# Rounded attention: row totals taken during the exponential, and the probability scaling shared between ScalarE and VectorE

A Trainium2 kernel in raw Bass, reviewed for correctness before it was run.

## The reference

~~~python
import numpy as np
import jax
import jax.numpy as jnp
def _softmax(x, axis=-1):
    return jax.nn.softmax(x, axis=axis)
def _gelu(x):
    return jax.nn.gelu(x, approximate=True)
def _silu(x):
    return jax.nn.silu(x)
def _sigmoid(x):
    return jax.nn.sigmoid(x)
def _layernorm(x, axis=-1, eps=1e-05):
    m = jnp.mean(x, axis=axis, keepdims=True)
    v = jnp.var(x, axis=axis, keepdims=True)
    return (x - m) / jnp.sqrt(v + eps)
def _scatter_add(tgt, idx, src, axis=0):
    return tgt.at[idx].add(src)
def _segment_sum(src, seg, n):
    return jax.ops.segment_sum(src, seg, n)
kernel_name = 'mk_sandwich_d2_jaxref_r8_08216d'
def setup_inputs(seed: int=0):
    np.random.seed(seed)
    _w = jnp.asarray
    def _L0_attn_setup():
        import jax, jax.numpy as jnp
        import numpy as np
        B, S, D = (2, 256, 256)
        H = 16
        HD = D // H
        key = jax.random.key(seed)
        k1, k2, k3, k4, k5 = jax.random.split(key, 5)
        x = jax.random.normal(k1, (B, S, D), dtype=jnp.bfloat16)
        W_qkv = (jax.random.normal(k2, (D, 3 * D), dtype=jnp.float32) * (1.0 / np.sqrt(D))).astype(jnp.bfloat16)
        b_qkv = (jax.random.normal(k3, (3 * D,), dtype=jnp.float32) * 0.02).astype(jnp.bfloat16)
        W_out = (jax.random.normal(k4, (D, D), dtype=jnp.float32) * (1.0 / np.sqrt(D))).astype(jnp.bfloat16)
        b_out = (jax.random.normal(k5, (D,), dtype=jnp.float32) * 0.02).astype(jnp.bfloat16)
        return {'x': x, 'W_qkv': W_qkv, 'b_qkv': b_qkv, 'W_out': W_out, 'b_out': b_out}
    _L0_attn_in = _L0_attn_setup()
    def _L0_ffn_setup():
        import jax, jax.numpy as jnp
        import numpy as np
        TOP_K = 4
        NUM_EXPERTS = 16
        key = jax.random.key(seed)
        ks = jax.random.split(key, 6)
        B, S, H, I, E = (2, 128, 256, 224, NUM_EXPERTS)
        return {'x': jax.random.normal(ks[0], (B, S, H), dtype=jnp.float32), 'router_w': jax.random.normal(ks[1], (E, H), dtype=jnp.float32) * 0.02, 'expert_bias': jnp.zeros((E,), dtype=jnp.float32), 'gate_proj': jax.random.normal(ks[2], (E, H, I), dtype=jnp.float32) * 0.02, 'up_proj': jax.random.normal(ks[3], (E, H, I), dtype=jnp.float32) * 0.02, 'down_proj': jax.random.normal(ks[4], (E, I, H), dtype=jnp.float32) * 0.02}
    _L0_ffn_in = _L0_ffn_setup()
    def _L1_attn_setup():
        import jax, jax.numpy as jnp
        import numpy as np
        B, S, D = (2, 256, 256)
        H = 32
        HD = D // H
        def _forgetting_attn(x, Wq, Wk, Wv, Wf, bf, Wo):
            b, s, _ = x.shape
            q = (x @ Wq.T).reshape(b, s, H, HD)
            k = (x @ Wk.T).reshape(b, s, H, HD)
            v = (x @ Wv.T).reshape(b, s, H, HD)
            f = jax.nn.log_sigmoid((x @ Wf.T + bf).astype(jnp.float32))
            c = jnp.cumsum(f, axis=1)
            scale = 1.0 / np.sqrt(HD)
            scores = jnp.einsum('bihd,bjhd->bhij', q, k) * scale
            scores = scores + (c[:, :, None, :] - c[:, None, :, :]).transpose(0, 3, 1, 2)
            causal = jnp.tril(jnp.ones((s, s), dtype=bool))
            scores = jnp.where(causal[None, None], scores, -jnp.inf)
            p = jax.nn.softmax(scores, axis=-1)
            o = jnp.einsum('bhij,bjhd->bihd', p, v).reshape(b, s, D)
            return o @ Wo.T
        key = jax.random.key(seed)
        ks = jax.random.split(key, 7)
        s = 1.0 / np.sqrt(D)
        return {'hidden_states': jax.random.normal(ks[0], (B, S, D), dtype=jnp.float32), 'Wq': jax.random.normal(ks[1], (D, D), dtype=jnp.float32) * s, 'Wk': jax.random.normal(ks[2], (D, D), dtype=jnp.float32) * s, 'Wv': jax.random.normal(ks[3], (D, D), dtype=jnp.float32) * s, 'Wf': jax.random.normal(ks[4], (H, D), dtype=jnp.float32) * s, 'bf': jax.random.normal(ks[5], (H,), dtype=jnp.float32) * 0.1, 'Wo': jax.random.normal(ks[6], (D, D), dtype=jnp.float32) * s}
    _L1_attn_in = _L1_attn_setup()
    def _L1_ffn_setup():
        import jax, jax.numpy as jnp
        import numpy as np
        HIDDEN = 256
        INTER = 1024
        B, S = (4, 128)
        def _qmatmul(x, w_int8, scale):
            y = jnp.einsum('bsh,ho->bso', x, w_int8.astype(x.dtype))
            return y * scale
        key = jax.random.key(seed)
        ks = jax.random.split(key, 7)
        x = jax.random.normal(ks[0], (B, S, HIDDEN), dtype=jnp.float32)
        w_gate = jax.random.randint(ks[1], (HIDDEN, INTER), -128, 128, dtype=jnp.int32).astype(jnp.int8)
        w_up = jax.random.randint(ks[2], (HIDDEN, INTER), -128, 128, dtype=jnp.int32).astype(jnp.int8)
        w_down = jax.random.randint(ks[3], (INTER, HIDDEN), -128, 128, dtype=jnp.int32).astype(jnp.int8)
        s_gate = jax.random.uniform(ks[4], (INTER,), dtype=jnp.float32) * 0.02 + 0.001
        s_up = jax.random.uniform(ks[5], (INTER,), dtype=jnp.float32) * 0.02 + 0.001
        s_down = jax.random.uniform(ks[6], (HIDDEN,), dtype=jnp.float32) * 0.02 + 0.001
        return {'x': x, 'w_gate': w_gate, 'w_up': w_up, 'w_down': w_down, 's_gate': s_gate, 's_up': s_up, 's_down': s_down}
    _L1_ffn_in = _L1_ffn_setup()
    _d = {'L0_attn_x': _L0_attn_in['x'], 'L0_attn_W_qkv': _L0_attn_in['W_qkv'], 'L0_attn_b_qkv': _L0_attn_in['b_qkv'], 'L0_attn_W_out': _L0_attn_in['W_out'], 'L0_attn_b_out': _L0_attn_in['b_out'], 'L0_ffn_router_w': _L0_ffn_in['router_w'], 'L0_ffn_expert_bias': _L0_ffn_in['expert_bias'], 'L0_ffn_gate_proj': _L0_ffn_in['gate_proj'], 'L0_ffn_up_proj': _L0_ffn_in['up_proj'], 'L0_ffn_down_proj': _L0_ffn_in['down_proj'], 'L1_attn_Wq': _L1_attn_in['Wq'], 'L1_attn_Wk': _L1_attn_in['Wk'], 'L1_attn_Wv': _L1_attn_in['Wv'], 'L1_attn_Wf': _L1_attn_in['Wf'], 'L1_attn_bf': _L1_attn_in['bf'], 'L1_attn_Wo': _L1_attn_in['Wo'], 'L1_ffn_w_gate': _L1_ffn_in['w_gate'], 'L1_ffn_w_up': _L1_ffn_in['w_up'], 'L1_ffn_w_down': _L1_ffn_in['w_down'], 'L1_ffn_s_gate': _L1_ffn_in['s_gate'], 'L1_ffn_s_up': _L1_ffn_in['s_up'], 'L1_ffn_s_down': _L1_ffn_in['s_down']}
    _x0 = _d['L0_attn_x']
    _d['L0_attn_x'] = jax.random.normal(jax.random.fold_in(jax.random.key(seed), 1), (2, 1024, 256), dtype=_x0.dtype)
    del _x0
    return _d
def reference(L0_attn_x, L0_attn_W_qkv, L0_attn_b_qkv, L0_attn_W_out, L0_attn_b_out, L0_ffn_router_w, L0_ffn_expert_bias, L0_ffn_gate_proj, L0_ffn_up_proj, L0_ffn_down_proj, L1_attn_Wq, L1_attn_Wk, L1_attn_Wv, L1_attn_Wf, L1_attn_bf, L1_attn_Wo, L1_ffn_w_gate, L1_ffn_w_up, L1_ffn_w_down, L1_ffn_s_gate, L1_ffn_s_up, L1_ffn_s_down):
    def _L0_attn_ref(x, W_qkv, b_qkv, W_out, b_out):
        import jax, jax.numpy as jnp
        import numpy as np
        B, S, D = (2, 256, 256)
        H = 16
        HD = D // H
        n_batch, n_tokens, _ = x.shape
        qkv = x @ W_qkv + b_qkv
        q, k, v = jnp.split(qkv, 3, axis=-1)
        q_h = q.reshape(n_batch, n_tokens, H, HD).transpose(0, 2, 1, 3)
        k_h = k.reshape(n_batch, n_tokens, H, HD).transpose(0, 2, 1, 3)
        v_h = v.reshape(n_batch, n_tokens, H, HD).transpose(0, 2, 1, 3)
        scale = jnp.asarray(np.sqrt(HD), dtype=x.dtype)
        coef = jnp.einsum('bhqd,bhkd->bhqk', q_h, k_h) / scale
        causal = jnp.tril(jnp.ones((n_tokens, n_tokens), dtype=bool))
        coef = jnp.where(causal[None, None], coef, jnp.asarray(-jnp.inf, dtype=coef.dtype))
        attn = jax.nn.softmax(coef, axis=-1)
        att_h = jnp.einsum('bhqk,bhkd->bhqd', attn, v_h)
        att = att_h.transpose(0, 2, 1, 3).reshape(n_batch, n_tokens, D)
        return att @ W_out + b_out
    def _L0_ffn_ref(x, router_w, expert_bias, gate_proj, up_proj, down_proj):
        import jax, jax.numpy as jnp
        import numpy as np
        TOP_K = 4
        NUM_EXPERTS = 16
        logits = jnp.einsum('bsh,eh->bse', x, router_w) + expert_bias
        scores = jax.nn.softmax(logits, axis=-1)
        top_w, top_idx = jax.lax.top_k(scores, TOP_K)
        top_w = top_w / jnp.sum(top_w, axis=-1, keepdims=True)
        g = jnp.einsum('bsh,khe->bske', x, gate_proj)
        u = jnp.einsum('bsh,khe->bske', x, up_proj)
        act = jax.nn.silu(g) * u
        out = jnp.einsum('bske,keh->bskh', act, down_proj)
        sel = jnp.take_along_axis(out, top_idx[..., None], axis=2)
        return jnp.sum(sel * top_w[..., None], axis=2)
    def _L1_attn_ref(hidden_states, Wq, Wk, Wv, Wf, bf, Wo):
        import jax, jax.numpy as jnp
        import numpy as np
        B, S, D = (2, 256, 256)
        H = 32
        HD = D // H
        def _forgetting_attn(x, Wq, Wk, Wv, Wf, bf, Wo):
            b, s, _ = x.shape
            q = (x @ Wq.T).reshape(b, s, H, HD)
            k = (x @ Wk.T).reshape(b, s, H, HD)
            v = (x @ Wv.T).reshape(b, s, H, HD)
            f = jax.nn.log_sigmoid((x @ Wf.T + bf).astype(jnp.float32))
            c = jnp.cumsum(f, axis=1)
            scale = 1.0 / np.sqrt(HD)
            scores = jnp.einsum('bihd,bjhd->bhij', q, k) * scale
            scores = scores + (c[:, :, None, :] - c[:, None, :, :]).transpose(0, 3, 1, 2)
            causal = jnp.tril(jnp.ones((s, s), dtype=bool))
            scores = jnp.where(causal[None, None], scores, -jnp.inf)
            p = jax.nn.softmax(scores, axis=-1)
            o = jnp.einsum('bhij,bjhd->bihd', p, v).reshape(b, s, D)
            return o @ Wo.T
        return _forgetting_attn(hidden_states, Wq, Wk, Wv, Wf, bf, Wo)
    def _L1_ffn_ref(x, w_gate, w_up, w_down, s_gate, s_up, s_down):
        import jax, jax.numpy as jnp
        import numpy as np
        HIDDEN = 256
        INTER = 1024
        B, S = (4, 128)
        def _qmatmul(x, w_int8, scale):
            y = jnp.einsum('bsh,ho->bso', x, w_int8.astype(x.dtype))
            return y * scale
        gate = jax.nn.silu(_qmatmul(x, w_gate, s_gate))
        up = _qmatmul(x, w_up, s_up)
        fuse = gate * up
        return _qmatmul(fuse, w_down, s_down)
    x = L0_attn_x
    x = x + _layernorm(_L0_attn_ref(_layernorm(x, axis=-1), L0_attn_W_qkv, L0_attn_b_qkv, L0_attn_W_out, L0_attn_b_out), axis=-1)
    x = x + _layernorm(_L0_ffn_ref(_layernorm(x, axis=-1), L0_ffn_router_w, L0_ffn_expert_bias, L0_ffn_gate_proj, L0_ffn_up_proj, L0_ffn_down_proj), axis=-1)
    x = x + _layernorm(_L1_attn_ref(_layernorm(x, axis=-1), L1_attn_Wq, L1_attn_Wk, L1_attn_Wv, L1_attn_Wf, L1_attn_bf, L1_attn_Wo), axis=-1)
    x = x + _layernorm(_L1_ffn_ref(_layernorm(x, axis=-1), L1_ffn_w_gate, L1_ffn_w_up, L1_ffn_w_down, L1_ffn_s_gate, L1_ffn_s_up, L1_ffn_s_down), axis=-1)
    return x
_drawn_inputs = setup_inputs
def setup_inputs(seed=0):
    import zlib
    import numpy as np
    out = dict(_drawn_inputs(seed))
    spreads = {'L0_ffn_expert_bias': (0.0, 0.1)}
    factors = {'L1_attn_bf': 2.934}
    for name, (base, spread) in spreads.items():
        noise = np.random.default_rng([zlib.crc32(name.encode()), seed]).standard_normal(out[name].shape)
        drawn = base * np.exp(spread * noise) if base else spread * noise
        out[name] = jnp.asarray(drawn.astype(out[name].dtype))
    for name, factor in factors.items():
        out[name] = (out[name] * factor).astype(out[name].dtype)
    return out
~~~

## The kernel before

This version passed the check below.

Parts that the change does not touch are left out, as marked.

~~~python
from contextlib import ExitStack
import concourse.bass as bass
from concourse import mybir
ALU = mybir.AluOpType
ACT = mybir.ActivationFunctionType
F32 = mybir.dt.float32
BF16 = mybir.dt.bfloat16
I8 = mybir.dt.int8
I32 = mybir.dt.int32
P = 128
B = 2
S = 1024
D = 256
T = B * S // P
TB = S // P
KC = D // P
EPS = 1e-5
E = 16
TOPK = 4
I0 = 224
IC = I0 // 2
I1 = 1024
FC = I1 // P
GT = 4
NG = T // GT
H1 = 32
MASKED = -1e30
TILES = 79
HI = 80
RIDE = 8
OUT = 4
CHOICES = TOPK * T
PER = 8
U32 = mybir.dt.uint32
class Core:
# ... lines 36 to 39 left out
    def sb(self, name, shape, dt):
        return self.ctx.enter_context(self.nc.sbuf_tensor(f"{self.tag}_{name}", shape, dt))
    def ps(self, name, shape, dt):
        return self.ctx.enter_context(self.nc.psum_tensor(f"{self.tag}_{name}", shape, dt))
    def sem(self, name):
        s = Core.semaphores.enter_context(self.nc.semaphore(f"{self.tag}_{name}"))
# ... lines 46 to 71 left out
class Norm:
# ... lines 73 to 92 left out
    def scales(self, dve):
# ... lines 94 to 102 left out
        dve.wait_ge(self.std_ready, 1)
        nc.vector.reciprocal(self.inv[:], self.std[:]).then_inc(self.chain, 1)
        dve.wait_ge(self.chain, 4)
        nc.vector.scalar_tensor_tensor(out=self.nmi[:], in0=self.mean[:], scalar=-1.0, in1=self.inv[:],
                                       op0=ALU.mult, op1=ALU.mult).then_inc(self.chain, 1)
        dve.wait_ge(self.chain, 5)
    def tile_on_act(self, act, t, x, out):
# ... lines 110 to 119 left out
    def tile(self, dve, t, x, out):
# ... lines 121 to 128 left out
        dve.wait_ge(self.less_done, t + 1)
        nc.vector.tensor_scalar(out, self.less[:, t % 2], self.inv[:, t:t + 1], None, ALU.mult).then_inc(self.normed, 1)
def normalise(nc, tag, x, xT=None, ident=None, dt=None, res=None, out=None):
    with ExitStack() as ctx:
# ... lines 133 to 153 left out
        def _(dve):
            if res is not None:
# ... lines 156 to 160 left out
                for t in range(T + 1):
                    if t < T:
                        if first.rounded:
                            first.tile(dve, t, y[:, t, :], yn[:, t, :])
# ... lines 165 to 175 left out
            if xT is not None:
                second.scales(dve)
                for t in range(T):
                    second.tile(dve, t, x[:, t, :], xn[:, t, :])
# ... lines 180 to 210 left out
def qkv0(nc, xT, w, b, bv, q_rows, k_rows, v_units):
    hd, heads = 16, 16
    with ExitStack() as ctx:
# ... lines 214 to 258 left out
        def _(act):
            for i in range(8 * KC):
                act.wait_ge(acc_ready, i + 1)
                if i >= 4:
                    act.wait_ge(qk_ready, i - 3)
                nc.scalar.mul(raw[:, i % 4, :], acc[:, i % 4, :], 0.25 if i // 4 < KC else 1.0).then_inc(raw_ready, 1)
            for t in range(T):
                act.wait_ge(v_acc, t + 1)
                if t >= 2:
                    act.wait_ge(v_ready, t - 1)
                nc.scalar.copy(vraw[:, t % 2, :], vacc[:, t % 2, 0:D]).then_inc(vraw_ready, 1)
        @block.vector
        def _(dve):
            dve.wait_ge(loaded, 48)
            nc.vector.tensor_scalar(bq[:, 0:KC], b_sb[:, 0:KC], 0.25, None, ALU.mult).then_inc(bias_ready, 1)
            nc.vector.tensor_copy(bq[:, KC:2 * KC], b_sb[:, KC:2 * KC]).then_inc(bias_ready, 1)
            dve.wait_ge(bias_ready, 2)
# ... lines 276 to 280 left out
            for t in range(T):
                dve.wait_ge(vraw_ready, t + 1)
                u0 = (t // TB) * (heads // 2)
                nc.vector.tensor_tensor(
                    out=v_units[:, u0:u0 + heads // 2, t % TB, :],
                    in0=vraw[:, t % 2, :].rearrange("p (u d) -> p u d", d=2 * hd),
                    in1=bv_sb[:, :].rearrange("p (u d) -> p u d", d=2 * hd), op=ALU.add).then_inc(v_ready, 1)
            dve.wait_ge(v_ready, T)
RING = 4
HW = 32
SLOTS = 3
SIDE = S // 2
ORDER = (1, 2, 5, 6, 7, 4, 3, 0)
POS = tuple(ORDER.index(qb) for qb in range(TB))
# ... lines 295 to 304 left out
CHUNKS = row_chunks()
NC = len(CHUNKS)
TURN = "turn"
def exp_groups():
    return [(kb, (h,)) for kb in range(TB // 2) for h in range(2)] + [(kb, (0, 1)) for kb in range(TB // 2, TB)]
GROUPS = exp_groups()
NGR = len(GROUPS)
GR = 6
VALUES = {1: (0,), 3: (1,), 5: (2,), 7: (3,), 9: (4, 5), 11: (6, 7)}
LATER = ((12, 13), (14, 15), (16, 17), (18, 19), (20, 21), (22, 23),
         (0, 1), (2,), (TURN, 3), (4, 5, 6), (7, 8, 9), (10, 11))
def row_entries(units):
    out = [(0, c) for c in range(NC // 2)]
    for u in range(-1, units):
        for slot in LATER:
            for what in slot:
                to = u + 1 if what == TURN or what >= NC // 2 else u + 2
                if to < units:
                    out.append((to, what))
    return out
def stairs():
    out = []
    for blk in range(TB):
        edges = (0, 32, 64, 96) if blk < 6 else (0, 43, 86)
        out += [(blk * P + lo, blk * P + hi, (blk + 1) * P) for lo, hi in zip(edges, edges[1:])]
    return out
STAIRS = len(stairs())
def items():
    out, at = [], 0
    for qb in range(TB):
        for h in range(2):
            out.append((qb, h, at))
            at += (qb + 1) * P
    return out, at
ITEMS, COLS = items()
NI = len(ITEMS)
TURNED = 8
LAG = 5
def rounded_attention(nc, units, hd, q_rows, k_rows, v_units, att, mask, ident_b, middle, gate, up, wparts):
    with ExitStack() as ctx:
        c = Core(nc, ctx, "a0")
        q_sb = c.sb("q", [P, 2, S], BF16)
        k_sb = c.sb("k", [P, 2, S], BF16)
        v_sb = c.sb("v", [P, 2, TB, 2 * hd], BF16)
        rows = c.sb("rows", [P, 2, COLS], BF16)
        unread = c.sb("unread", [P, 2, S], BF16)
        turned_sb = c.sb("turned_sb", [P, TURNED, TB, P], BF16)
        mx = c.sb("mx", [P, 2, NI], BF16)
        total = c.sb("total", [P, 2, NI], F32)
        totb = c.sb("totb", [P, 2, NI], BF16)
        inv = c.sb("inv", [P, 2, NI], F32)
        raw = c.sb("raw", [P, 2, KC, 2, I0], F32)
        rest = c.sb("rest", [P, KC, 2 * I0], F32)
        sc = c.ps("sc", [P, 3, 2, 512], F32)
        o = c.ps("o", [P, 2, 512], F32)
        split_done = c.sem("split_done")
        raw_loaded = (c.sem("raw_loaded0"), c.sem("raw_loaded1"))
        names = ("sc_ready", "maxed", "less_max", "exp_done", "summed", "inv_ready", "p_ready", "pv_done", "o_copied", "v_ready")
        (sc_ready, maxed, less_max, exp_done, summed, inv_ready, p_ready, pv_done, o_copied,
         v_ready) = (c.sem(n) for n in names)
        turned = [c.sem(f"turned{i}") for i in range(TURNED)]
        qk_loaded = (c.sem("qk_loaded0"), c.sem("qk_loaded1"))
        mid = middle(Core(nc, ctx, "mid"), sc, o, rows[:, (units - 2) % 2])
        block = ctx.enter_context(nc.Block())
        total_items = units * NI
        @block.sync
        def _(sp):
            def load(u):
                for h in range(2):
                    at = u * (2 * hd) + h * hd
                    sp.dma_start(q_sb[32 * h:32 * h + hd, u % 2], q_rows[at:at + hd, :]).then_inc(qk_loaded[u % 2], 16)
                    sp.dma_start(k_sb[32 * h:32 * h + hd, u % 2], k_rows[at:at + hd, :]).then_inc(qk_loaded[u % 2], 16)
            load(0)
            load(1)
            mid.load(sp)
            for u in range(units):
                if u + 2 < units:
                    sp.wait_ge(sc_ready, NI * (u + 1))
                    load(u + 2)
                for e, (qb, h, at) in enumerate(ITEMS):
                    n = NI * u + e
                    sp.wait_ge(p_ready, n + 1)
                    if n >= TURNED:
                        sp.wait_ge(pv_done, n - TURNED + 1)
                    sp.dma_start_transpose(turned_sb[:, n % TURNED, 0:qb + 1, :],
                                           rows[:, u % 2, at:at + (qb + 1) * P]).then_inc(turned[n % TURNED], 16)
            mid.store(sp)
        @block.tensor
        def _(pe):
            def scores(n):
                u, (qb, h, _) = n // NI, ITEMS[n % NI]
                if n % NI == 0:
                    pe.wait_ge(qk_loaded[u % 2], 64 * (u // 2 + 1))
                if n >= 3:
                    pe.wait_ge(maxed, n - 2)
                for lo in range(0, (qb + 1) * P, 512):
                    w = min(512, (qb + 1) * P - lo)
                    last = nc.tensor.matmul(sc[:, n % 3, lo // 512, 0:w],
                                            q_sb[32 * h:32 * h + hd, u % 2, qb * P:(qb + 1) * P],
                                            k_sb[32 * h:32 * h + hd, u % 2, lo:lo + w], start=True, stop=True)
                last.then_inc(sc_ready, 1)
            def values(n):
                u, (qb, h, _) = n // NI, ITEMS[n % NI]
                if n % NI == 0:
                    pe.wait_ge(v_ready, u + 1)
                    if u >= 2:
                        pe.wait_ge(o_copied, u - 1)
                pe.wait_ge(turned[n % TURNED], 16 * (n // TURNED + 1))
                for kb in range(qb + 1):
                    last = nc.tensor.matmul(o[:, u % 2, (2 * qb + h) * hd:(2 * qb + h + 1) * hd],
                                            turned_sb[:, n % TURNED, kb, :], v_sb[:, u % 2, kb, h * hd:(h + 1) * hd],
                                            start=(kb == 0), stop=(kb == qb))
                last.then_inc(pv_done, 1)
            for n in range(NI):
                scores(n)
            for n in range(total_items + LAG):
                if n + NI < total_items:
                    scores(n + NI)
                if n >= LAG:
                    values(n - LAG)
                if n - LAG == total_items - NI - 1:
                    pe.wait_ge(maxed, total_items)
                    mid.turn_att(pe, 0)
                    mid.turn_att(pe, 1)
                if n - LAG == total_items - NI + 3:
                    mid.project(pe, 0)
                if n - LAG == total_items - NI + 7:
                    mid.project(pe, 1)
            pe.wait_ge(o_copied, units)
            mid.turn_att(pe, 2)
            mid.project(pe, 2)
            mid.turn_att(pe, 3)
            mid.project(pe, 3)
            for g in range(NG):
                mid.turn_x(pe, g)
                mid.route(pe, g)
        @block.scalar
        def _(act):
            def exp(n):
                u, (qb, h, at) = n // NI, ITEMS[n % NI]
                row = rows[:, u % 2, at:at + (qb + 1) * P]
                act.wait_ge(less_max, n + 1)
                nc.scalar.activation(row, row, ACT.Exp).then_inc(exp_done, 1)
            def total_of(n):
                u, e = n // NI, n % NI
                qb, h, at = ITEMS[e]
                w = (qb + 1) * P
                act.wait_ge(exp_done, n + 1)
                if n >= 2:
                    act.wait_ge(summed, n - 1)
                nc.scalar.activation(unread[:, n % 2, 0:w], rows[:, u % 2, at:at + w], ACT.Copy,
                                     accum_out=total[:, u % 2, e:e + 1]).then_inc(summed, 1)
            def finish(u):
                act.wait_ge(pv_done, NI * (u + 1))
                nc.scalar.copy(att[:, :, u * (2 * hd):(u + 1) * (2 * hd)],
                               o[:, u % 2, 0:TB * 2 * hd].rearrange("p (q d) -> p q d", q=TB)).then_inc(o_copied, 1)
            def load_expert(e):
                if e >= 2:
                    act.wait_ge(split_done, 4 * (e - 1))
                for i, w in enumerate((gate, up)):
                    act.dma_start(raw[:, e % 2, :, i, :], w[e].rearrange("(k p) i -> p k i", p=P)).then_inc(raw_loaded[e % 2], 16)
            load_expert(0)
            load_expert(1)
            for n in range(total_items):
                if n % NI == NI - 2 and n // NI + 2 < E:
                    load_expert(n // NI + 2)
                exp(n)
                if n:
                    total_of(n - 1)
                if n % NI == LAG + 1 and n // NI >= 2:
                    finish(n // NI - 2)
            total_of(total_items - 1)
            mid.copy_att(act, 0)
            mid.copy_att(act, 1)
            finish(units - 2)
            mid.copy_raw(act, 0)
            mid.copy_raw(act, 1)
            mid.less_mean_y(act, 0)
            mid.less_mean_y(act, 1)
            mid.less_mean_x(act, 0)
            finish(units - 1)
            mid.copy_att(act, 2)
            mid.copy_raw(act, 2)
            mid.copy_att(act, 3)
            mid.copy_raw(act, 3)
            mid.less_mean_x(act, 1)
            for g in (0, 1):
                mid.scale_x(act, g)
                mid.copy_x(act, g)
            mid.less_mean_y(act, 2)
            mid.less_mean_y(act, 3)
            mid.less_mean_x(act, 2)
            mid.scale_x(act, 2)
            mid.less_mean_x(act, 3)
            mid.copy_x(act, 2)
            mid.scale_x(act, 3)
            mid.copy_x(act, 3)
        @block.gpsimd
        def _(pool):
            def split(e):
                pool.wait_ge(raw_loaded[e % 2], 32 * (e // 2 + 1))
                at = slice(e * KC, (e + 1) * KC)
                def step(i, ins):
                    if i or e:
                        pool.wait_ge(split_done, 4 * e + i)
                    ins().then_inc(split_done, 1)
                split3(nc.gpsimd, raw[:, e % 2].rearrange("p k w i -> p k (w i)"), wparts[:, 0, at], wparts[:, 1, at], wparts[:, 2, at],
                       rest[:], step)
            for u in range(units):
                if u >= 2:
                    pool.wait_ge(pv_done, NI * (u - 1))
                nc.gpsimd.tensor_copy(v_sb[:, u % 2], v_units[:, u]).then_inc(v_ready, 1)
                if u < E:
                    split(u)
            pool.wait_ge(split_done, 4 * E)
            nc.gpsimd.memset(mid.half[:], 0.5).then_inc(mid.half_set, 1)
            pool.wait_ge(mid.half_set, 1)
            for first in (0, 2):
                for of in (mid.of_y, mid.of_x):
                    of.root(pool, first, mid.half)
                    of.root(pool, first + 1, mid.half)
        @block.vector
        def _(dve):
            def maximum(n):
                u, e = n // NI, n % NI
                qb, h, at = ITEMS[e]
                w = (qb + 1) * P
                dve.wait_ge(sc_ready, n + 1)
                if u >= 2:
                    dve.wait_ge(pv_done, n - 2 * NI + 1)
                nc.vector.tensor_tensor_reduce(
                    out=rows[:, u % 2, at:at + w], in0=sc[:, n % 3].rearrange("p a n -> p (a n)")[:, 0:w],
                    in1=mask[:, S - w:S], scale=1.0, scalar=-3e38, op0=ALU.add, op1=ALU.max,
                    accum_out=mx[:, u % 2, e:e + 1]).then_inc(maxed, 1)
            def less(n):
                u, e = n // NI, n % NI
                qb, h, at = ITEMS[e]
                row = rows[:, u % 2, at:at + (qb + 1) * P]
                dve.wait_ge(maxed, n + 1)
                nc.vector.tensor_scalar(row, row, mx[:, u % 2, e:e + 1], None, ALU.subtract).then_inc(less_max, 1)
            def total_rounded(u, first, end):
                dve.wait_ge(summed, NI * u + end)
                nc.vector.tensor_copy(totb[:, u % 2, first:end], total[:, u % 2, first:end]).then_inc(inv_ready, 1)
            def inverse(u, first, end):
                done = 4 * u + (2 if first else 0)
                dve.wait_ge(inv_ready, done + 1)
                nc.vector.reciprocal(inv[:, u % 2, first:end], totb[:, u % 2, first:end]).then_inc(inv_ready, 1)
                dve.wait_ge(inv_ready, done + 2)
            def scale(n):
                u, e = n // NI, n % NI
                qb, h, at = ITEMS[e]
                row = rows[:, u % 2, at:at + (qb + 1) * P]
                nc.vector.tensor_scalar(row, row, inv[:, u % 2, e:e + 1], None, ALU.mult).then_inc(p_ready, 1)
            for n in range(NI):
                maximum(n)
                less(n)
            for u in range(units):
                for e in range(NI):
                    n = NI * u + e
                    ahead = n + NI < total_items
                    if ahead:
                        maximum(n + NI)
                    if e == 0:
                        total_rounded(u, 0, NI // 2)
                    if e == NI // 2 - 2:
                        total_rounded(u, NI // 2, NI)
                    if e:
                        scale(n)
                    if ahead:
                        less(n + NI)
                    if e == 0:
                        inverse(u, 0, NI // 2)
                        scale(n)
                    if e == NI // 2 - 2:
                        inverse(u, NI // 2, NI)
            for first in (0, 2):
                mid.biased(dve, first)
                mid.biased(dve, first + 1)
                if first == 0:
                    mid.split_router(dve)
                mid.residual(dve, first)
                mid.residual(dve, first + 1)
                mid.of_x.invert(dve, first)
                mid.of_x.invert(dve, first + 1)
            mid.biased_logits(dve)
def attention(nc, tag, units, hd, m_row, dt, load, k_steps, k_sb, v_units, o_rows, mask, ident_b):
    entries = row_entries(units)
    entry_of = {e: i for i, e in enumerate(entries)}
    with ExitStack() as ctx:
        c = Core(nc, ctx, tag)
        q_sb = c.sb("q", [P, RING, S], BF16)
        v_sb = c.sb("v", [P, RING, TB, 2, HW], dt)
        oT = c.sb("oT", [4 * HW, 2, SIDE], F32)
        probs = c.sb("probs", [P, GR, S], dt)
        unread = c.sb("unread", [P, SLOTS, 512], BF16)
        mx = c.sb("mx", [P, 2, 2, TB, 2], F32)
        mcol = c.sb("mcol", [P, 2, TB, 2, 64], BF16)
        row = c.ps("row", [P, SLOTS, 512], F32)
        st = c.ps("st", [P, 2, S], F32)
        o = c.ps("o", [4 * HW, SIDE], F32)
        names = ("row_ready", "row_free", "m_parts", "m_clear", "st_ready", "exp_done", "masked",
                 "pv_done", "v_ready", "o_copied", "v_clear", "steps_loaded")
        (row_ready, row_free, m_parts, m_clear, st_ready, exp_done, masked, pv_done, v_ready, o_copied,
         v_clear, steps_loaded) = (c.sem(n) for n in names)
        stored = [c.sem("stored_a"), c.sem("stored_b")]
        qk_loaded = [c.sem(f"qk_loaded{j}") for j in range(RING)]
        block = ctx.enter_context(nc.Block())
        def columns(kb, h):
            lo, hi = columns_of(kb)
            return (lo, hi, 0) if kb < TB // 2 else (lo, hi, h * SIDE - lo)
        def group_of(kb, h):
            return 2 * kb + h if kb < TB // 2 else TB + kb - TB // 2
        @block.sync
        def _(sp):
# ... lines 619 to 621 left out
            for u in range(units):
                if u and u + 3 < units:
                    sp.wait_ge(st_ready, NGR * u)
                    load(sp, u + 3, q_sb[:, (u + 3) % RING], k_sb[:, (u + 3) % RING], qk_loaded[(u + 3) % RING])
                sp.wait_ge(o_copied, u + 1)
                sp.dma_start(o_rows[u * 4 * HW:(u + 1) * 4 * HW, :], oT[:, u % 2]).then_inc(stored[u % 2], 16)
            for k in range(2):
                sp.wait_ge(stored[k], 16 * (units // 2))
        @block.tensor
        def _(pe):
# ... lines 632 to 654 left out
            def scores(u, g, part):
                kb, heads = GROUPS[g]
                n = NGR * u + g
                if part == 0:
                    if g == 0:
                        pe.wait_ge(row_free, entry_of[u, TURN] + 1)
                    if n >= 2:
                        pe.wait_ge(exp_done, n - 1)
                lo, hi = columns_of(kb)
                if len(heads) == 1:
# ... lines 665 to 671 left out
            def values(u, kb):
                if kb == 0:
                    pe.wait_ge(v_ready, u + 1)
                    if u:
                        pe.wait_ge(o_copied, u)
                pe.wait_ge(masked, TB * u + kb + 1)
                for side in range(2):
                    for h in range(2):
# ... lines 680 to 684 left out
                        last = nc.tensor.matmul(o[at:at + HW, first - SIDE * side:end - SIDE * side],
                                                v_sb[:, u % RING, kb, h, :],
                                                probs[:, (NGR * u + group_of(kb, h)) % GR, to + first:to + end],
                                                start=(kb == 0), stop=(kb >= TB - 2), skip_group_check=True)
                last.then_inc(pv_done, 1)
            pe.wait_ge(steps_loaded, 32)
            for i in range(NC // 2):
# ... lines 692 to 712 left out
        def _(act):
            def copy_out(u):
                act.wait_ge(pv_done, TB * (u + 1))
                if u >= 2:
                    act.wait_ge(stored[u % 2], 16 * (u // 2))
                nc.scalar.copy(oT[:, u % 2], o[:]).then_inc(o_copied, 1)
            for u in range(units):
                for g, (kb, heads) in enumerate(GROUPS):
# ... lines 721 to 723 left out
                    if n >= GR:
                        gone = GROUPS[(n - GR) % NGR][0]
                        act.wait_ge(pv_done, TB * ((n - GR) // NGR) + gone + 1)
                    if len(heads) == 1:
                        nc.scalar.activation(probs[:, n % GR, lo:hi], st[:, n % 2, lo:hi], ACT.Exp).then_inc(exp_done, 1)
                    else:
                        w = hi - lo
                        nc.scalar.activation(probs[:, n % GR].rearrange("p (h n) -> p h n", h=2)[:, :, 0:w],
                                             st[:, n % 2].rearrange("p (h n) -> p h n", h=2)[:, :, 0:w],
                                             ACT.Exp).then_inc(exp_done, 1)
                    if g == 0 and u:
                        copy_out(u - 1)
            copy_out(units - 1)
        @block.gpsimd
        def _(pool):
            def copy_v(u):
                if u >= RING:
                    pool.wait_ge(pv_done, TB * (u - RING + 1))
                nc.gpsimd.tensor_copy(v_sb[:, u % RING, :, :, 0:hd + 1], v_units[:, u]).then_inc(v_ready, 1)
            def causal(u, kb):
                n = NGR * u + group_of(kb, 1)
                pool.wait_ge(exp_done, n + 1)
                lo, _, _ = columns(kb, 0)
                if kb < TB // 2:
# ... lines 748 to 763 left out
        def _(dve):
            nc.vector.memset(mcol[:], 0.0).then_inc(m_clear, 1)
            dve.wait_ge(m_clear, 1)
            def max_of(u, i):
# ... lines 768 to 773 left out
                if lo + w == (qb + 1) * P:
                    at = S - w
                    nc.vector.tensor_tensor_reduce(
                        out=unread[:, n % SLOTS, 0:w], in0=tile[:, 0:w], in1=mask[:, at:at + w], scale=1.0,
                        scalar=-3e38, op0=ALU.add, op1=ALU.max, accum_out=top).then_inc(row_free, 1)
                else:
                    nc.vector.tensor_reduce(top, tile[:, 0:w], mybir.AxisListType.X, ALU.max).then_inc(row_free, 1)
            def parts_of_max(u):
# ... lines 782 to 785 left out
                dve.wait_ge(m_parts, 3 * u + 1)
                nc.vector.tensor_scalar(m[:, :, :, m_row], top, -1.0, None, ALU.mult).then_inc(m_parts, 1)
                dve.wait_ge(m_parts, 3 * u + 2)
                nc.vector.scalar_tensor_tensor(out=m[:, :, :, m_row + 1], in0=top, scalar=-1.0,
                                               in1=m[:, :, :, m_row], op0=ALU.mult, op1=ALU.subtract).then_inc(m_parts, 1)
            def add_max(u):
                n = entry_of[u, TURN]
# ... lines 793 to 802 left out
class Scales:
# ... lines 804 to 818 left out
    def spread(self, dve, g):
# ... lines 820 to 828 left out
        dve.wait_ge(self.mean_ready, g + 1)
        nc.vector.tensor_scalar(self.less[:, at], self.mean[:, at], -1.0, None, ALU.mult).then_inc(self.less_ready, 1)
    def root(self, pool, g, half):
        at = slice(GT * g, GT * (g + 1))
# ... lines 833 to 835 left out
    def invert(self, dve, g):
        at = slice(GT * g, GT * (g + 1))
        dve.wait_ge(self.std_ready, g + 1)
        self.nc.vector.reciprocal(self.inv[:, at], self.std[:, at]).then_inc(self.inv_ready, 1)
class Middle:
    def __init__(self, nc, c, att, a, x, xT, lg, ident, rows, sc, o, free):
        self.nc, self.att, self.a, self.x, self.xT, self.lg, self.ident = nc, att, a, x, xT, lg, ident
        self.rows = rows
# ... lines 844 to 938 left out
    def scale_x(self, act, g):
        act.wait_ge(self.of_x.inv_ready, g + 1)
        for t in self.tiles(g):
            act.wait_ge(self.less_x_ready, t + 1)
# ... lines 943 to 969 left out
    def residual(self, dve, g):
        nc, x = self.nc, self.x
        self.of_y.invert(dve, g)
        dve.wait_ge(self.of_y.inv_ready, g + 1)
        first = GT * g
        for t in range(first, first + GT + 2):
# ... lines 976 to 992 left out
def project_rows(nc, tag, o_rows, w, of_head, y, norm):
# ... lines 994 to 996 left out
    with ExitStack() as ctx:
# ... lines 998 to 1008 left out
        def load(eng, n, k):
            eng.dma_start(o[:, n, k, :], rows[n // 2, k, :, n % 2, 0:hd, :]).then_inc(loaded[n], 16)
        def tile(t):
            return t // TB * TB + ORDER[t % TB]
# ... lines 1013 to 1029 left out
        def _(dve):
# ... lines 1031 to 1034 left out
            for n in range(pieces):
                dve.wait_ge(loaded[n], 32)
                dve.wait_ge(spread, n + 1)
                nc.vector.tensor_tensor(out=o[:, n], in0=inverse[:, n % 2], in1=o[:, n], op=ALU.mult).then_inc(divided, 1)
            for t in range(T):
                dve.wait_ge(y_ready, t + 1)
# ... lines 1041 to 1066 left out
def split3(engine, src, h, m, l, rest, step):
# ... lines 1068 to 1070 left out
    step(3, lambda: engine.tensor_tensor(out=l, in0=rest, in1=m, op=ALU.subtract))
def gather_of(rows, source, taken, gathered):
    def gather(pool, i):
        pool.indirect_dma_start(taken[:, i % RIDE, :], None, rows,
                                bass.IndirectOffsetOnAxis(ap=source[:, i:i + 1], axis=0)).then_inc(gathered[i % RIDE], 16)
    return gather
def router(nc, a, lg, wd, wd_loaded, chosen, which, source, target, gather):
    with ExitStack() as ctx:
# ... lines 1079 to 1153 left out
        def _(act):
            act.wait_ge(chain, 2)
            nc.scalar.activation(ex[:], lm[:], ACT.Exp).then_inc(ex_ready, 1)
            for g in range(groups):
                act.wait_ge(tall_ready, g + 1)
                nc.scalar.activation(high[:, g * PER:(g + 1) * PER, 0, :], tall[:, g % 2], ACT.Identity,
                                     scale=nth[:, 0:1]).then_inc(nth_ready, 1)
        @block.gpsimd
        def _(pool):
            nc.gpsimd.memset(every[:], 1.0).then_inc(ones_set, 1)
            for g in range(groups):
                pool.wait_ge(tall_ready, g + 1)
                nc.gpsimd.tensor_tensor(out=high[:, g * PER:(g + 1) * PER, 1, :], in0=tall[:, g % 2],
                                        in1=order[:, g * PER:(g + 1) * PER].unsqueeze(2).broadcast_to([P, PER, HI]),
                                        op=ALU.mult).then_inc(order_ready, 1)
            pool.wait_ge(indexed, 1)
            for i in range(RIDE):
# ... lines 1171 to 1246 left out
def experts(nc, wparts, wd, wd_loaded, which, target, taken, gathered, gather, ident_f, ident_b, out_rows):
    with ExitStack() as ctx:
# ... lines 1249 to 1322 left out
        def _(act):
            for i in range(TILES + 3):
# ... lines 1325 to 1329 left out
                if 1 <= i <= TILES:
                    j = i - 1
                    act.wait_ge(gu_ready, j + 1)
                    if j >= 2:
                        act.wait_ge(gated, j - 1)
                    nc.scalar.activation(th[:, j % 2], gu[:, j % 2, 0:I0], ACT.Tanh, scale=0.5).then_inc(th_ready, 1)
                if i >= 3:
                    j = i - 3
# ... lines 1338 to 1342 left out
        def _(dve):
            for i in range(TILES + 1):
                if i < TILES:
# ... lines 1346 to 1348 left out
                    nc.vector.scalar_tensor_tensor(out=tmp[:, i % 2], in0=th[:, i % 2], scalar=1.0, in1=gu[:, i % 2, 0:I0],
                                                   op0=ALU.add, op1=ALU.mult).then_inc(gated, 1)
                    dve.wait_ge(gated, i + 1)
                    if i >= 2:
                        dve.wait_ge(ht_ready, i - 1)
                    nc.vector.tensor_tensor(out=hid[:, i % 2], in0=tmp[:, i % 2], in1=gu[:, i % 2, I0:2 * I0],
                                            op=ALU.mult).then_inc(hid_ready, 1)
                if i >= 1:
                    j = i - 1
# ... lines 1358 to 1362 left out
def combine(nc, out_rows, chosen, y, norm):
    with ExitStack() as ctx:
# ... lines 1365 to 1372 left out
        def load(eng, t):
            if t >= ring:
                eng.wait_ge(summed, t - ring + 1)
            eng.dma_start(made[:, t % ring], rows[t]).then_inc(loaded[t % ring], 16)
        @block.sync
        def _(sp):
# ... lines 1379 to 1381 left out
        def _(act):
            for t in range(1, ring, 2):
                load(act, t)
            for t in range(T):
# ... lines 1386 to 1388 left out
                nc.scalar.activation(part[:, t % 2, 0], made[:, t % ring, 0, :], ACT.Identity,
                                     scale=chosen[:, t, 0:1]).then_inc(scaled, 1)
                if t % 2 == 0 and t and t + ring - 1 < T:
                    load(act, t + ring - 1)
# ... lines 1393 to 1406 left out
GATE_STEPS = (1, 3, 5, 6)
def qkv1(nc, xT, wq, wk, wv, wf, bf, q_rows, k_rows, v_units, k_sb, q_tail, k_tail):
    hd = D // H1
    with ExitStack() as ctx:
# ... lines 1411 to 1503 left out
        def _(act):
# ... lines 1505 to 1518 left out
            for n in range(16):
                act.wait_ge(acc_ready, n + 1)
                if n >= 2:
                    act.wait_ge(split_done, 4 * (n - 1))
                nc.scalar.mul(qf[:, n % 2, :], acc[:, n % 2, :], hd ** -0.5 if n < 8 else 1.0).then_inc(qf_ready, 1)
                act.wait_ge(v_acc, n + 1)
                u0 = (n // TB) * (H1 // 2)
# ... lines 1526 to 1576 left out
def int8_mlp(nc, xT, wg, wu, wdn, sg, su, sd, y, norm):
    with ExitStack() as ctx:
# ... lines 1579 to 1663 left out
        def _(act):
# ... lines 1665 to 1669 left out
            for n in range(FC * NG):
# ... lines 1671 to 1673 left out
                nc.scalar.activation(th[:, n % 2, :], gu[:, n % 2, 0, :], ACT.Tanh,
                                     scale=half[:, n % FC:n % FC + 1]).then_inc(th_ready, 1)
                if n % FC == 2 and n // FC + 2 < NG:
                    round_high(act, n // FC + 2)
# ... lines 1678 to 1680 left out
        def _(dve):
# ... lines 1682 to 1687 left out
            dve.wait_ge(s_loaded, 48)
            nc.vector.tensor_scalar(half[:], s_sb[:, 0], 0.5, None, ALU.mult).then_inc(scales, 1)
            nc.vector.scalar_tensor_tensor(out=both[:], in0=s_sb[:, 0], scalar=0.5, in1=s_sb[:, 1],
                                           op0=ALU.mult, op1=ALU.mult).then_inc(scales, 1)
            dve.wait_ge(scales, 2)
            less_high(dve, 1)
            less_middle(dve, 1)
            def silu(n):
# ... lines 1696 to 1698 left out
                nc.vector.scalar_tensor_tensor(out=tmp[:, n % 2, :], in0=th[:, n % 2, :], scalar=1.0,
                                               in1=gu[:, n % 2, 0, :], op0=ALU.add, op1=ALU.mult).then_inc(gated, 1)
                dve.wait_ge(gated, n + 1)
                ch = n % FC
                nc.vector.scalar_tensor_tensor(out=fuse[:, n // FC % 2, ch, :], in0=tmp[:, n % 2, :],
                                               scalar=both[:, ch:ch + 1], in1=gu[:, n % 2, 1, :],
                                               op0=ALU.mult, op1=ALU.mult).then_inc(fused, 1)
                if ch == 3 and n // FC + 2 < NG:
                    less_high(dve, n // FC + 2)
# ... lines 1708 to 1711 left out
            for g in range(NG):
                for i in range(GT):
# ... lines 1714 to 1717 left out
                    dve.wait_ge(dn_ready, n + 1)
                    nc.vector.tensor_tensor(out=y[:, n, :], in0=dn[:, n % 4, 0:D], in1=sd_sb[:], op=ALU.mult).then_inc(y_ready, 1)
                    if n:
                        dve.wait_ge(y_ready, n)
# ... lines 1722 to 1724 left out
def forget_attention(nc, a, x1, xf, y, norm, ident_f, ident_b, mask):
    hd = D // H1
    units = B * H1 // 2
    q_rows = nc.dram_tensor("q1_rows", (8 * B * D, S), BF16, kind="Internal").ap()
    k_rows = nc.dram_tensor("k1_rows", (8 * B * D, S), BF16, kind="Internal").ap()
    data = 6 * hd
    with ExitStack() as ctx:
# ... lines 1732 to 1734 left out
        o_rows = nc.dram_tensor("o1_rows", (units * 4 * HW, SIDE), F32, kind="Internal").ap()
# ... lines 1736 to 1754 left out
def program(nc, a, out):
    with ExitStack() as ctx:
# ... lines 1757 to 1761 left out
        q0_rows = nc.dram_tensor("q0_rows", (B * D, S), BF16, kind="Internal").ap()
        k0_rows = nc.dram_tensor("k0_rows", (B * D, S), BF16, kind="Internal").ap()
        xn_rows = nc.dram_tensor("xn_rows", (B * S, D), BF16, kind="Internal").ap()
        out_rows = nc.dram_tensor("out_rows", (TOPK * B * S + TILES * P, D), F32, kind="Internal").ap()
# ... lines 1766 to 1815 left out
def kernel(**inputs):
# ... lines 1817 to 1853 left out
    for name, v in arrays.items():
        v = _np.ascontiguousarray(v)
        feed[f"in_{name}"] = v
        aps[name] = nc.dram_tensor(f"in_{name}", v.shape, _mybir.dt.from_np(v.dtype), kind="ExternalInput").ap()
    out = nc.dram_tensor("out_0", (B, S, D), _mybir.dt.float32, kind="ExternalOutput").ap()
# ... lines 1859 to 1862 left out
~~~

## The change

The change drops the separate ScalarE pass that copied each exponentiated row only to sum it; the Exp activation now writes the row total itself through `accum_out`. The freed ScalarE time goes to scaling the rows of the second head of each pair, while VectorE keeps the rows of the first head. Each engine signals finished rows on its own semaphore, `p0_ready` or `p1_ready`, and the transposing DMA waits on the one that belongs to the row's head.

~~~diff
--- before.py
+++ after.py
@@ -346,9 +346,8 @@
         q_sb = c.sb("q", [P, 2, S], BF16)
         k_sb = c.sb("k", [P, 2, S], BF16)
         v_sb = c.sb("v", [P, 2, TB, 2 * hd], BF16)
         rows = c.sb("rows", [P, 2, COLS], BF16)
-        unread = c.sb("unread", [P, 2, S], BF16)
         turned_sb = c.sb("turned_sb", [P, TURNED, TB, P], BF16)
         mx = c.sb("mx", [P, 2, NI], BF16)
         total = c.sb("total", [P, 2, NI], F32)
         totb = c.sb("totb", [P, 2, NI], BF16)
@@ -358,10 +357,10 @@
         sc = c.ps("sc", [P, 3, 2, 512], F32)
         o = c.ps("o", [P, 2, 512], F32)
         split_done = c.sem("split_done")
         raw_loaded = (c.sem("raw_loaded0"), c.sem("raw_loaded1"))
-        names = ("sc_ready", "maxed", "less_max", "exp_done", "summed", "inv_ready", "p_ready", "pv_done", "o_copied", "v_ready")
-        (sc_ready, maxed, less_max, exp_done, summed, inv_ready, p_ready, pv_done, o_copied,
+        names = ("sc_ready", "maxed", "less_max", "exp_done", "inv_ready", "p0_ready", "p1_ready", "pv_done", "o_copied", "v_ready")
+        (sc_ready, maxed, less_max, exp_done, inv_ready, p0_ready, p1_ready, pv_done, o_copied,
          v_ready) = (c.sem(n) for n in names)
         turned = [c.sem(f"turned{i}") for i in range(TURNED)]
         qk_loaded = (c.sem("qk_loaded0"), c.sem("qk_loaded1"))
         mid = middle(Core(nc, ctx, "mid"), sc, o, rows[:, (units - 2) % 2])
@@ -382,9 +381,9 @@
                     sp.wait_ge(sc_ready, NI * (u + 1))
                     load(u + 2)
                 for e, (qb, h, at) in enumerate(ITEMS):
                     n = NI * u + e
-                    sp.wait_ge(p_ready, n + 1)
+                    sp.wait_ge((p0_ready, p1_ready)[h], TB * u + qb + 1)
                     if n >= TURNED:
                         sp.wait_ge(pv_done, n - TURNED + 1)
                     sp.dma_start_transpose(turned_sb[:, n % TURNED, 0:qb + 1, :],
                                            rows[:, u % 2, at:at + (qb + 1) * P]).then_inc(turned[n % TURNED], 16)
@@ -443,18 +442,14 @@
             def exp(n):
                 u, (qb, h, at) = n // NI, ITEMS[n % NI]
                 row = rows[:, u % 2, at:at + (qb + 1) * P]
                 act.wait_ge(less_max, n + 1)
-                nc.scalar.activation(row, row, ACT.Exp).then_inc(exp_done, 1)
-            def total_of(n):
-                u, e = n // NI, n % NI
-                qb, h, at = ITEMS[e]
-                w = (qb + 1) * P
-                act.wait_ge(exp_done, n + 1)
-                if n >= 2:
-                    act.wait_ge(summed, n - 1)
-                nc.scalar.activation(unread[:, n % 2, 0:w], rows[:, u % 2, at:at + w], ACT.Copy,
-                                     accum_out=total[:, u % 2, e:e + 1]).then_inc(summed, 1)
+                nc.scalar.activation(row, row, ACT.Exp, accum_out=total[:, u % 2, n % NI:n % NI + 1]).then_inc(exp_done, 1)
+            def scale(n):
+                u, (qb, h, at) = n // NI, ITEMS[n % NI]
+                act.wait_ge(inv_ready, 4 * u + (2 if n % NI < NI // 2 else 4))
+                row = rows[:, u % 2, at:at + (qb + 1) * P]
+                nc.scalar.activation(row, row, ACT.Copy, scale=inv[:, u % 2, n % NI:n % NI + 1]).then_inc(p1_ready, 1)
             def finish(u):
                 act.wait_ge(pv_done, NI * (u + 1))
                 nc.scalar.copy(att[:, :, u * (2 * hd):(u + 1) * (2 * hd)],
                                o[:, u % 2, 0:TB * 2 * hd].rearrange("p (q d) -> p q d", q=TB)).then_inc(o_copied, 1)
@@ -468,13 +463,14 @@
             for n in range(total_items):
                 if n % NI == NI - 2 and n // NI + 2 < E:
                     load_expert(n // NI + 2)
                 exp(n)
-                if n:
-                    total_of(n - 1)
+                if n >= NI and ITEMS[n % NI][1] == 1:
+                    scale(n - NI)
                 if n % NI == LAG + 1 and n // NI >= 2:
                     finish(n // NI - 2)
-            total_of(total_items - 1)
+            for e in range(1, NI, 2):
+                scale(total_items - NI + e)
             mid.copy_att(act, 0)
             mid.copy_att(act, 1)
             finish(units - 2)
             mid.copy_raw(act, 0)
@@ -542,9 +538,9 @@
                 row = rows[:, u % 2, at:at + (qb + 1) * P]
                 dve.wait_ge(maxed, n + 1)
                 nc.vector.tensor_scalar(row, row, mx[:, u % 2, e:e + 1], None, ALU.subtract).then_inc(less_max, 1)
             def total_rounded(u, first, end):
-                dve.wait_ge(summed, NI * u + end)
+                dve.wait_ge(exp_done, NI * u + end)
                 nc.vector.tensor_copy(totb[:, u % 2, first:end], total[:, u % 2, first:end]).then_inc(inv_ready, 1)
             def inverse(u, first, end):
                 done = 4 * u + (2 if first else 0)
                 dve.wait_ge(inv_ready, done + 1)
@@ -553,9 +549,9 @@
             def scale(n):
                 u, e = n // NI, n % NI
                 qb, h, at = ITEMS[e]
                 row = rows[:, u % 2, at:at + (qb + 1) * P]
-                nc.vector.tensor_scalar(row, row, inv[:, u % 2, e:e + 1], None, ALU.mult).then_inc(p_ready, 1)
+                nc.vector.tensor_scalar(row, row, inv[:, u % 2, e:e + 1], None, ALU.mult).then_inc(p0_ready, 1)
             for n in range(NI):
                 maximum(n)
                 less(n)
             for u in range(units):
@@ -567,9 +563,9 @@
                     if e == 0:
                         total_rounded(u, 0, NI // 2)
                     if e == NI // 2 - 2:
                         total_rounded(u, NI // 2, NI)
-                    if e:
+                    if e and ITEMS[e][1] == 0:
                         scale(n)
                     if ahead:
                         less(n + NI)
                     if e == 0:
~~~

## The check

The check is the build for the chip, then a run in the instruction-level simulator with its race detector on. The run must end, and the outputs must be finite and agree with the reference within bounds. The ways it can end:

A. it passes
B. a data race: two accesses to the same memory (SBUF, PSUM or DRAM) that nothing orders, a PSUM bank conflict among them
C. a semaphore race: a wait that different increments can meet, or an increment or clear that is not ordered with a wait and can change what the wait sees
D. deadlock or hang: instructions wait on each other for ever, whether the build finds the cycle, the simulator stops, or the run times out
E. NaN or inf turns up in an output or on the way
F. wrong values: finite, but they differ from the reference by more than the check allows
G. a read of memory that was never written or still holds another tile's data, or an access out of bounds
H. the build refuses the kernel: no space, an operand or instruction that the hardware rules do not allow, or a check of the builder such as low-precision accumulation
I. the chip stops the program with an error

## The review, before the run

**Counts.** `ITEMS` alternates heads, so e = 2·qb + h, NI = 16 and TB = 8.
- VectorE scales e = 0 after `inverse(u, 0, NI // 2)` and the other even e under `if e and ITEMS[e][1] == 0`. That is 8 increments of `p0_ready` per unit, in qb order.
- ScalarE scales odd e one unit late through `scale(n - NI)`, and the last unit in `for e in range(1, NI, 2)`. That is 8 increments of `p1_ready` per unit, in qb order.
- The wait `TB * u + qb + 1` matches both. Each semaphore has a single incrementing engine, so two engines cannot satisfy one count between them.
- `inv_ready` still gets 4 increments per unit, all from VectorE. The reciprocals are increments 4u+2 and 4u+4, exactly what ScalarE's `scale` waits for.

**`rows`.**
- VectorE `less` precedes `exp` by `less_max`.
- `exp` precedes VectorE's scale because `total_rounded` waits `exp_done` for the whole half.
- `exp` precedes ScalarE's scale through `exp_done`, the rounded copy, the reciprocal and `inv_ready`, so the same-engine read after write has a semaphore path.
- The scale precedes the transpose by `p0_ready` or `p1_ready`.
- The buffer is reused by `maximum` two units later behind `pv_done >= n - 2*NI + 1`. That wait covers scale, DMA and matmul of the old item.
- `middle` reuses the buffer of unit `units - 2`. It had to follow that unit's transposes already, and the new ScalarE writes come before those transposes.

**`inv`.** This buffer gains a reader on another engine.
- `inverse(u)` overwrites what ScalarE read for unit u-2.
- At (u, 0), `maximum(n + NI)` has waited `pv_done >= 16(u-1) + 1`, so every row of unit u-2 was scaled, turned and consumed.
- The last unit issues no `maximum`. The final one in the previous unit waited `pv_done >= 16(units-2)`, which covers unit units-3, the earlier user of that half.

**`total`.** `exp` of unit u overwrites columns that `total_rounded(u-2)` read. VectorE waited for that copy inside `inverse` before issuing the `less` that releases this `exp`, so it is ordered. Items use different columns. `totb` is unchanged.

**Deadlock.**
- `exp(n)` needs `less(n)` from VectorE step n-16. `scale(n - 16)` needs reciprocals from steps 0 and 6 of the previous unit.
- VectorE step n waits for values of item n-16. If odd, ScalarE scales that item right after `exp(n)`, which is already released.
- TensorE `values(k - 5)` needs `exp(k + 11)`, whose scores were issued five trips earlier.
- `finish(u-2)` at e = 6 needs all of unit u-2, which ScalarE scaled during unit u-1.
- At the tail, ScalarE's eight scales precede `mid.copy_att`. They wait only on VectorE steps 0 and 6 of the last unit, which wait only on `exp_done` and on VectorE's own `inv_ready` increments. No cycle.

**Build.**
- `unread`, `summed` and `p_ready` have no remaining use in the function. The semaphore count stays at ten names, and SBUF use shrinks.
- `accum_out` stays fp32 with a bf16 output, as the removed Copy had.
- `ACT.Copy` with a `[P,1]` scale is new in the visible text; other calls use `ACT.Identity` for that. The Trainium skill's ScalarE page allows scale as a per-partition pointer operand, so only a small doubt remains.

**Numerics.** This deserves the least trust.
- The old total summed exponentials already rounded to bf16. The Trainium skill's activation-tables page says the accumulator adds the fp32 results, so the new total sums unrounded values.
- Over 500 keys the rounding errors average to under 1e-4 relative, while one bf16 step of `totb` is about 5e-3. Perhaps 1–2% of row totals therefore round to the neighbour.
- Such a flip moves one head of one token by about 0.4–0.8%, which could change a near-tied top-4 expert choice for a few of 2048 tokens.
- Differences in fp32 summation order already cause bf16 flips of comparable effect downstream, and the earlier version passed with those.
- The ScalarE product with fp32 `inv`, rounded to bf16, is the same arithmetic VectorE did. The row maximum is subtracted and its own term is 1, so the total stays positive and finite.

Chances: A 0.80, B 0.03, C 0.01, D 0.01, E 0.005, F 0.11, G 0.005, H 0.025, I 0.005.

Forecast: A

## The result

The version gave wrong values.

~~~text
output 0 (2, 1024, 256): relative error 2.204e-02 (under 2e-2 is asked for); farthest at (0, 715, 223): 5.276542663574219 for 2.6609816551208496
~~~

## Why

The evidence points to the row total, which is now summed at another precision.

**What changed.** Before, `exp` wrote the exponentials into `rows`, a BF16 buffer. `total_of` then read that row back through `ACT.Copy` and summed it with `accum_out`, so the total was a sum of exponentials already rounded to bf16. Now one instruction does both: `nc.scalar.activation(row, row, ACT.Exp, accum_out=total[:, u % 2, n % NI:n % NI + 1])`. The Trainium skill's page "ScalarE activation tables: per-element evaluation and per-set limits" says the accumulator adds the fp32 results. The row is still stored in bf16, but the total adds the values before that rounding.

The reference takes `jax.nn.softmax` of a bf16 `coef`. By its dtypes, its exponentials are bf16 before they are summed, and the sum returns to bf16. The old pair of passes, followed by `totb`, copied that chain. The new total is more exact and should match the reference less well.

**Size.** Rounding to bf16 moves a term by about 0.17% rms. Scores here have a spread near 1, so a row of n keys counts like about n/2.7 equal terms. The totals then differ by about 1e-4 at 500 keys and 9e-4 at 10 keys. One step of `totb` is 0.4–0.8%, so on average some 2% of the totals land on the neighbouring value. There are 16 heads × 2048 tokens = 32768 totals, so several hundred move. At 2% per total, 1 − 0.98^16 ≈ 28% of the tokens have at least one moved head.

A moved total scales a whole probability row by one step. That alone cannot turn 2.66 into 5.28. Downstream, however, `top_k` makes a hard choice among 16 experts. A token whose fourth and fifth scores nearly tie can swap one of its four experts, and its row then changes by an amount of order one. A few such swaps among the affected tokens are plausible.

If the relative error is a ratio of norms, which the message does not say, 2e-2 admits 2048 × 4e-4 ≈ 0.82 of one average token's squared size. A handful of swapped tokens reaches that. A result just over the limit with one value far off fits this picture.

**What does not fit.** An ignored `scale` in the ScalarE `scale`, or a wrong transpose of all its rows, would leave half the heads unnormalised or mixed. The error would then be far above 2.2%. The `p0_ready`/`p1_ready` counts, `inv_ready` and the buffer reuse hold as the review worked them out.

**Smallest repair (not run).**
- Take `accum_out` off the Exp.
- Restore `unread`, `summed` and `total_of`, with its call after each `exp` and `total_of(total_items - 1)` ahead of the final loop of scales.
- Make `total_rounded` wait on `summed` again.

This removes the suspected cause, because the total again adds the values that are stored and used. The split of the scaling between VectorE and ScalarE can stay. ScalarE's `scale` waits on `inv_ready`, which would again lie behind `summed`.

**Not settled.** No run separates the new total from the ScalarE scaling. Both engines should form the same fp32 product and round it to bf16, but that is reasoned, not run. The earlier version's error is not shown, so it may already have stood near the limit. That token 715 swapped an expert is inferred.

## On a chip

The same harm is likely on a chip: the activation-tables page states, as measured on trn2 for the functions tested, that the accumulator sums fp32 results, so the total would again differ from a sum of bf16 values. Which tokens change expert, and whether the error passes 2e-2 there, is not shown.

## The review in hindsight

The review named the cause and still chose A, giving F 0.11. It found that "the new total sums unrounded values", called the place the least trusted, and foresaw a changed expert choice "for a few of 2048 tokens".

The step that went wrong is "Differences in fp32 summation order already cause bf16 flips of comparable effect downstream, and the earlier version passed with those." The first half was not checked. Reordering an fp32 sum moves it by something near 1e-7, about a thousand times less than the 1e-4 just computed, so a bf16 rounding flips far less often because of it. The earlier version did pass, but a pass says nothing of the margin left.

The review did not multiply out its "1–2% of row totals". Multiplied by 16 heads and 2048 tokens, that is 330–650 moved totals, and 15–28% of tokens touched. It took 500 keys as typical, though the causal mask gives early rows few keys and larger differences. It never asked how many swapped tokens a tolerance can bear, although the check as printed gave no figure and the 2e-2 came only with the result. The code alone gave the contrast: `rows` is BF16, the removed `total_of` read it back, and the reference's softmax works in bf16.

## What to carry to other kernels

When a sum is fused into the instruction that produces its terms, ask whether the accumulator sees them before or after the output dtype rounds them; on ScalarE it adds the fp32 results. A more exact value can be the wrong one when the reference rounds at that point. Where a hard choice such as top-k lies downstream, multiply the chance of a rounding flip by the number of rows and heads, and compare the resulting swaps with the tolerance. That the previous version passed shows no margin.
